# A change to a kernel

A Trainium2 kernel in Tile for eight cores. Each change is traced through the code before it is run; then its result is given, and at the end why.

## The inputs

From the reference program:

~~~python
kernel_name = 'mk_recurrent_d1_jaxref_r4_2a51d3'
~~~

The reference program's inputs, by name, type and shape, before any split over the cores:

~~~text
L0_attn_x: bfloat16 [8, 512, 512]
L0_attn_Wq: bfloat16 [512, 256]
L0_attn_Wk: bfloat16 [512, 256]
L0_attn_Wkg1: bfloat16 [512, 16]
L0_attn_Wkg2: bfloat16 [16, 256]
L0_attn_bkg2: bfloat16 [256]
L0_attn_Wv: bfloat16 [512, 512]
L0_attn_Wg: bfloat16 [512, 512]
L0_attn_bg: bfloat16 [512]
L0_attn_Wo: bfloat16 [512, 512]
L0_attn_ln1_w: bfloat16 [512]
L0_attn_ln2_w: bfloat16 [512]
L0_attn_W1: bfloat16 [512, 1408]
L0_attn_W3: bfloat16 [512, 1408]
L0_attn_W2: bfloat16 [1408, 512]
L0_ffn_U: bfloat16 [8, 512, 64]
L0_ffn_V: bfloat16 [8, 64, 512]
L0_ffn_W1: bfloat16 [512, 512]
L0_ffn_b1: bfloat16 [512]
L0_ffn_W2: bfloat16 [512, 8]
L0_ffn_b2: bfloat16 [8]
~~~

## The kernel

This version passes the check below.

~~~python
import math
import concourse.bass as bass
import concourse.tile as tile
from concourse import mybir
from concourse.replica_groups import get_cc_xor_peer_info
BF = mybir.dt.bfloat16
F32 = mybir.dt.float32
ACT = mybir.ActivationFunctionType
ALU = mybir.AluOpType
AX = mybir.AxisListType
EPS = 1e-5
ET = mybir.EngineType
def input_shard_spec():
    return {"L0_attn_x": (("core_a", "core_b", "hbm"), None, None)}
def kernel(tc, ins, outs):
    nc = tc.nc
    ins = {k: v[tuple(slice(None) for _ in v.shape)] for k, v in ins.items()}
    out = outs[0]
    x = ins["L0_attn_x"]
    pe, act, dve, pool, sp = nc.tensor, nc.scalar, nc.vector, nc.gpsimd, nc.sync
    with (
        tc.tile_pool(name="sb", bufs=1) as sb,
        tc.tile_pool(name="rot", bufs=2) as rot,
        tc.tile_pool(name="ps", bufs=1, space=bass.MemoryType.PSUM) as ps,
    ):
        nxt = {"a": 0, "b": 0}
        def bank(i, shape, dt=F32, name="pb"):
            return ps.tile(shape, dt, name=name, tag="bank%d" % i)
        def psa(shape, dt=F32, name="pa"):
            nxt["a"] += 1
            return bank((nxt["a"] - 1) % 4, shape, dt, name)
        def psb(shape, dt=F32, name="pb"):
            nxt["b"] += 1
            return bank(4 + (nxt["b"] - 1) % 4, shape, dt, name)
        eng = {ET.PE, ET.Activation, ET.DVE, ET.Pool, ET.SP}
        with tc.manual_schedule(engines=eng):
            emit(tc, nc, sb, rot, psa, psb, bank, nxt, ins, out)
def emit(tc, nc, sb, rot, psa, psb, bank, nxt, ins, out):
    pe, act, dve, pool, sp = nc.tensor, nc.scalar, nc.vector, nc.gpsimd, nc.sync
    x = ins["L0_attn_x"]
    act.preload_act_table_set("natural_log_exp_and_others")
    xs = sb.tile([128, 4, 512], BF, name="xs")
    xr = x[0].rearrange("(a p) d -> a p d", p=128)
    for a, e in enumerate((sp, act, sp, act)):
        e.dma_start(out=xs[:, a, :], in_=xr[a])
    def wload(eng, key, k, n):
        t = sb.tile([128, k, n], BF, name="w_" + key)
        eng.dma_start(out=t[:], in_=ins[key].rearrange("(k p) n -> p k n", p=128))
        return t
    pvb = sb.tile([128, 18], BF, name="pvb")
    off = {}
    o = 0
    for key, k in (("L0_attn_ln1_w", 4), ("L0_attn_bkg2", 2), ("L0_ffn_b1", 4), ("L0_attn_bg", 4), ("L0_attn_ln2_w", 4)):
        off[key] = o
        o += k
    def load_vec(eng, key, k):
        eng.dma_start(out=pvb[:, off[key]:off[key] + k], in_=ins[key].rearrange("(k p) -> p k", p=128))
    def pvec(key, i, n=1):
        return pvb[:, off[key] + i:off[key] + i + n]
    wkg1 = sb.tile([128, 4, 32], BF, name="wkg1")
    nc.vector.memset(wkg1[:], 0.0)
    sp.dma_start(out=wkg1[:, :, 0:16], in_=ins["L0_attn_Wkg1"].rearrange("(k p) n -> p k n", p=128))
    wkg2 = sb.tile([128, 256], BF, name="wkg2")
    nc.vector.memset(wkg2[:], 0.0)
    def load_kg2(eng, k):
        eng.dma_start(out=wkg2[32 * k:32 * k + 16, :], in_=ins["L0_attn_Wkg2"])
    load_kg2(act, 0)
    load_kg2(act, 1)
    vn = sb.tile([128, 4, 512], BF, name="vn", tag="tO")
    sp.dma_start(out=vn[:], in_=ins["L0_ffn_V"].rearrange("(a b) r d -> (b r) a d", b=2))
    wv = wload(sp, "L0_attn_Wv", 4, 512)
    wk = wload(sp, "L0_attn_Wk", 4, 256)
    load_kg2(sp, 2)
    load_kg2(sp, 3)
    wq = wload(sp, "L0_attn_Wq", 4, 256)
    load_vec(sp, "L0_ffn_b1", 4)
    b2b = sb.tile([128, 8], BF, name="b2b")
    sp.dma_start(out=b2b[:], in_=ins["L0_ffn_b2"].partition_broadcast(128))
    load_vec(sp, "L0_attn_bg", 4)
    load_vec(sp, "L0_attn_ln2_w", 4)
    wf1 = wload(sp, "L0_ffn_W1", 4, 512)
    wf2 = wload(sp, "L0_ffn_W2", 4, 8)
    wg = wload(sp, "L0_attn_Wg", 4, 512)
    un = sb.tile([128, 4, 8, 64], BF, name="un", tag="tS")
    for a in range(4):
        sp.dma_start(out=un[:, a], in_=ins["L0_ffn_U"][:, a * 128:(a + 1) * 128, :].rearrange("k p r -> p k r"))
    wo = wload(sp, "L0_attn_Wo", 4, 512)
    w1 = wload(sp, "L0_attn_W1", 4, 1408)
    w3 = wload(sp, "L0_attn_W3", 4, 1408)
    w2 = wload(sp, "L0_attn_W2", 11, 512)
    warm = sb.tile([128, 512], BF, name="warm")
    nc.vector.memset(warm[:], 0.0)
    def const(shape, name, dt=BF):
        return sb.tile(shape, dt, name=name)
    cbias = const([128, 5], "cbias", F32)
    for i, val in enumerate((EPS, EPS * EPS, 1.0, math.log(32 ** -0.5), 0.0)):
        pool.memset(cbias[:, i:i + 1], val)
    ident = const([128, 128], "ident")
    pool.memset(ident[:], 0.0)
    pool.affine_select(out=ident[:], in_=ident[:], compare_op=ALU.not_equal, fill=1.0, base=0,
                       pattern=[[-1, 128]], channel_multiplier=1)
    load_vec(pool, "L0_attn_ln1_w", 4)
    load_vec(pool, "L0_attn_bkg2", 2)
    lnw = const([128, 8], "lnw", F32)
    def band(t, val, nb, step, width):
        pool.memset(t, val)
        pool.affine_select(out=t, in_=t, compare_op=ALU.is_ge, fill=0.0, base=0,
                           pattern=[[-step, nb], [0, width]], channel_multiplier=1)
        pool.affine_select(out=t, in_=t, compare_op=ALU.is_ge, fill=0.0, base=step - 1,
                           pattern=[[step, nb], [0, width]], channel_multiplier=-1)
    bk16 = const([128, 8, 32], "bk16")
    band(bk16[:], 1.0, 8, 16, 32)
    pool.tensor_copy(out=lnw[:, 0:4], in_=pvec("L0_attn_ln1_w", 0, 4))
    tmask = const([128, 2, 128], "tmask")
    for hh in range(2):
        pool.tensor_copy(out=tmask[0:64, hh, :], in_=bk16[0:64, 0:4, :].rearrange("p a b -> p (a b)"))
        pool.tensor_copy(out=tmask[64:128, hh, :], in_=bk16[64:128, 4:8, :].rearrange("p a b -> p (a b)"))
    pmask = const([128, 2], "pmask", F32)
    pm4 = const([128, 4, 2], "pm4", F32)
    pool.tensor_copy(out=pm4[:], in_=bk16[:, :, 0].rearrange("p (a b) -> p a b", b=2))
    pool.tensor_tensor(out=pm4[:, 0:2], in0=pm4[:, 0:2], in1=pm4[:, 2:4], op=ALU.add)
    pool.tensor_tensor(out=pmask[:], in0=pm4[:, 0], in1=pm4[:, 1], op=ALU.add)
    cau = const([128, 128], "cau")
    pool.memset(cau[:], 1.0)
    pool.affine_select(out=cau[:], in_=cau[:], compare_op=ALU.is_ge, fill=0.0, base=0,
                       pattern=[[1, 128]], channel_multiplier=-1)
    causal = const([128, 64], "causal")
    pool.tensor_copy(out=causal[0:64, :], in_=cau[0:64, 0:64])
    pool.tensor_copy(out=causal[64:128, :], in_=cau[64:128, 64:128])
    def centre_wv():
        wsum = sb.tile([128, 4, 16, 16], F32, name="wsum", tag="tA")
        wvv = wv[:].rearrange("p k (h d) -> p k h d", d=32)
        pool.tensor_tensor(out=wsum[:], in0=wvv[:, :, :, 0:16], in1=wvv[:, :, :, 16:32], op=ALU.add)
        for n in (8, 4, 2, 1):
            pool.tensor_tensor(out=wsum[:, :, :, 0:n], in0=wsum[:, :, :, 0:n], in1=wsum[:, :, :, n:2 * n], op=ALU.add)
        wmean = sb.tile([128, 4, 16, 1], BF, name="wmean")
        pool.tensor_scalar(out=wmean[:], in0=wsum[:, :, :, 0:1], scalar1=1.0 / 32, scalar2=None, op0=ALU.mult)
        for k in range(4):
            pool.tensor_tensor(out=wvv[:, k], in0=wvv[:, k], in1=wmean[:, k].to_broadcast([128, 16, 32]), op=ALU.subtract)
    nhalf = const([128, 4], "nhalf", F32)
    bd32 = const([128, 4, 32], "bd32")
    var4 = const([128, 32], "var4")
    rs4 = const([128, 6], "rs4")
    rsel = const([128, 4, 32], "rsel")
    sel8 = const([128, 2, 64], "sel8")
    al4 = const([128, 4, 4, 32], "al4")
    def selectors():
        pool.memset(nhalf[:], -0.5)
        pool.tensor_copy(out=lnw[:, 4:8], in_=pvec("L0_attn_ln2_w", 0, 4))
        band(bd32[:], 1.0 / 32.0, 4, 32, 32)
        pool.memset(var4[:], 0.0)
        pool.tensor_copy(out=var4[:, 0:4], in_=bd32[:, :, 0])
        pool.memset(rs4[:], 0.0)
        for g in range(4):
            pool.tensor_tensor(out=rs4[:, 0:4], in0=rs4[:, 0:4], in1=ident[:, 32 * g:32 * g + 4], op=ALU.add)
            pool.tensor_tensor(out=rs4[:, 4:6], in0=rs4[:, 4:6], in1=ident[:, 34 * g:34 * g + 2], op=ALU.add)
        pool.tensor_copy(out=rsel[:], in_=rs4[:, 0:4].unsqueeze(2).to_broadcast([128, 4, 32]))
        pool.tensor_copy(out=sel8[:], in_=rs4[:, 4:6].unsqueeze(2).to_broadcast([128, 2, 64]))
        pool.memset(al4[:], 0.0)
    recv = sb.tile([128, 7, 2048], BF, name="recv")
    fin = sb.tile([128, 4, 512], BF, name="fin", tag="tM")
    units = [(0, 0, 512), (1, 0, 512), (2, 0, 512)] + [(3, c, 256) for c in range(0, 512, 256)]
    with tc.collective(replica_groups=[list(range(8))], shared_outs=[recv[:]], sems=len(units)) as cc:
        compute(locals())
        recv4 = recv[:].rearrange("p r (a d) -> p r a d", a=4)
        for arm in tc.SwitchCoreId([ET.Pool, ET.SP], n=128):
            rank = arm.logical % 8
            if rank == 0:
                cc.wait_entry_barrier(synchronizes=[recv[:]])
            for u, (a, c0, cn) in enumerate(units):
                cs = slice(c0, c0 + cn)
                if rank:
                    info = get_cc_xor_peer_info(arm.logical, rank)
                    cc.remote_dma(recv4[:, rank - 1, a, cs], fin[:, a, cs], remote_sem=cc.sems[u],
                                  pid=info.peer_pid, routing_id=info.peer_routing_id, dma_engine_mask=info.peer_dma_mask)
                else:
                    inc = sum(bin(get_cc_xor_peer_info(arm.logical ^ r, r).peer_dma_mask).count("1") for r in range(1, 8))
                    if c0 == 0 and a < 3:
                        sp.dma_start(out=out[0, a * 128:a * 128 + 128, :], in_=fin[:, a, :])
                    elif u == len(units) - 1:
                        sp.dma_start(out=out[0, a * 128:a * 128 + 128, :], in_=fin[:, a, :])
                    cc.wait_inc(cc.sems[u], inc, acquire=[recv4[:, :, a, cs]])
                    sp.dma_start(out=out[1:8, a * 128:a * 128 + 128, cs].rearrange("r p d -> p r d"), in_=recv4[:, :, a, cs])
def compute(env):
    warm = env["warm"]
    (nc, tc, sb, rot, psa, psb, bank, pvec, units, fin) = (env[k] for k in "nc tc sb rot psa psb bank pvec units fin".split())
    (xs, wkg1, wkg2, wk, wq, wv, wf1, wf2, wg, vn, un, wo, w1, w3, w2) = (
        env[k] for k in "xs wkg1 wkg2 wk wq wv wf1 wf2 wg vn un wo w1 w3 w2".split())
    (cbias, ident, tmask, pmask, causal, b2b, nhalf, var4, rsel, sel8, lnw, al4, selectors) = (
        env[k] for k in "cbias ident tmask pmask causal b2b nhalf var4 rsel sel8 lnw al4 selectors".split())
    pe, act, dve, pool, sp = nc.tensor, nc.scalar, nc.vector, nc.gpsimd, nc.sync
    def proj(p, w, m, src):
        for k in range(4):
            pe.matmul(p[:], lhsT=w[:, k, m * 128:m * 128 + 128], rhs=src[:, k, :], start=k == 0, stop=k == 3)
        return p
    vT = sb.tile([128, 4, 512], BF, name="vT")
    uT = sb.tile([128, 4, 512], BF, name="uT", tag="tD")
    def vT_tr(i):
        p = bank(i, [128, 2, 512], BF, "ptv")
        for d in range(2):
            for a in range(4):
                pe.transpose(p[:, d, a * 128:a * 128 + 128], vn[:, a, (2 * i + d) * 128:(2 * i + d) * 128 + 128], ident[:])
        return p
    xn = sb.tile([128, 4, 512], BF, name="xn")
    hn = sb.tile([128, 4, 512], BF, name="hn", tag="tH")
    xnT = sb.tile([128, 4, 512], BF, name="xnT")
    hT = sb.tile([128, 4, 512], BF, name="hT")
    mv = sb.tile([128, 4, 2], F32, name="mv")
    rr = sb.tile([128, 4, 2], F32, name="rr")
    st = sb.tile([128, 4, 6], F32, name="st")
    def ln_stats(half):
        for a in (2 * half, 2 * half + 1):
            dve.bn_stats(out=st[:, a, :], in_=xs[:, a, :])
        for a in (2 * half, 2 * half + 1):
            dve.bn_aggr(out=mv[:, a, :], in_=st[:, a, :])
        s = slice(2 * half, 2 * half + 2)
        act.activation(out=rr[:, s, 0], in_=mv[:, s, 1], func=ACT.Ln, bias=cbias[:, 0:1], scale=1.0)
        act.activation(out=rr[:, s, 1], in_=mv[:, s, 1], func=ACT.Ln, bias=cbias[:, 1:2], scale=1.0 + EPS)
        act.activation(out=rr[:, s, :], in_=rr[:, s, :], func=ACT.Exp, scale=-0.5)
    def normed(dst, a, i):
        dve.tensor_scalar(out=dst[:, a, :], in0=xs[:, a, :], scalar1=mv[:, a, 0:1], scalar2=rr[:, a, i:i + 1],
                          op0=ALU.subtract, op1=ALU.mult)
    def tr_half(src, half, name, bk=None):
        pt = psb([128, 4, 256], BF, name) if bk is None else bank(bk, [128, 4, 256], BF, name)
        for b in range(2):
            for k in range(4):
                pe.transpose(pt[:, k, b * 128:b * 128 + 128], src[:, 2 * half + b, k * 128:k * 128 + 128], ident[:])
        return pt
    HS = [slice(0, 256), slice(256, 512)]
    wrm = bank(7, [128, 512], F32, "wrm")
    for _ in range(11):
        pe.matmul(wrm[:], lhsT=warm[:, 0:128], rhs=warm[:], start=True, stop=True)
    ln_stats(0)
    ln_stats(1)
    for a in range(4):
        normed(hn, a, 1)
    tq = sb.tile([128, 4], BF, name="tq")
    tqf = sb.tile([128, 4], F32, name="tqf")
    env["centre_wv"]()
    ph = [[None, None], [None, None]]
    def hn_half(half):
        for i in range(2):
            p = ph[half][i] = bank(4 + 2 * half + i, [128, 2, 256], BF, "pth")
            for b in range(2):
                for k in range(2):
                    pe.transpose(p[:, k, b * 128:b * 128 + 128], hn[:, 2 * half + b, (2 * i + k) * 128:(2 * i + k) * 128 + 128], ident[:])
        for k in range(2):
            act.activation(out=hT[:, k, HS[half]], in_=ph[half][0][:, k, :], func=ACT.Copy, scale=lnw[:, k:k + 1])
            dve.tensor_scalar(out=hT[:, 2 + k, HS[half]], in0=ph[half][1][:, k, :], scalar1=lnw[:, 2 + k:3 + k], scalar2=None, op0=ALU.mult)
    hn_half(0)
    dve.reciprocal(out=tqf[:], in_=rr[:, :, 1])
    dve.tensor_tensor(out=tq[:], in0=tqf[:], in1=rr[:, :, 0], op=ALU.mult)
    pv_ = [vT_tr(0)]
    hn_half(1)
    tb = bank(3, [128, 512], F32, "tb")
    for a in range(4):
        pe.matmul(tb[:, a * 128:a * 128 + 128], lhsT=tq[:, a:a + 1].to_broadcast([128, 128]), rhs=ident[:], start=True, stop=True)
    g1 = bank(2, [128, 512], F32, "g1")
    for k in range(4):
        pe.matmul(g1[32 * k:32 * k + 32, :], lhsT=wkg1[:, k, :], rhs=hT[:, k, :], start=True, stop=True, tile_position=(0, 32 * k))
    g1s = sb.tile([128, 512], BF, name="g1s")
    pv_ += [vT_tr(1)]
    dve.tensor_copy(out=vT[:, 0:2, :], in_=pv_[0][:])
    tbs = sb.tile([128, 512], BF, name="tbs", tag="lnv")
    act.copy(out=tbs[:], in_=tb[:])
    act.copy(out=g1s[:], in_=g1[:])
    act.copy(out=vT[:, 2:4, :], in_=pv_[1][:])
    def xnT_ev(half):
        for i in range(2):
            dve.tensor_tensor(out=xnT[:, 2 * i:2 * i + 2, HS[half]], in0=ph[half][i][:],
                              in1=tbs[:, HS[half]].unsqueeze(1).to_broadcast([128, 2, 256]), op=ALU.mult)
    az = sb.tile([128, 2, 512], F32, name="az", tag="tZ")
    mz = sb.tile([128, 2, 512], F32, name="mz", tag="tM")
    G = sb.tile([128, 2, 512], F32, name="G", tag="tG")
    D = sb.tile([128, 2, 512], F32, name="D", tag="tD")
    Gv = G[:].rearrange("p h (c t) -> p h c t", t=64)
    Dv = D[:].rearrange("p h (c t) -> p h c t", t=64)
    eq = sb.tile([128, 2, 512], BF, name="eq")
    ek = sb.tile([128, 2, 512], BF, name="ek")
    dc = sb.tile([128, 2, 7], F32, name="dc")
    pk = [bank(3, [128, 512], F32, "pk")]
    def pk0(ks):
        for k in ks:
            pe.matmul(pk[0][:], lhsT=wk[:, k, 0:128], rhs=hT[:, k, :], start=k == 0, stop=k == 3)
    pk0((0, 1))
    zs = []
    for hh in range(2):
        z = bank(2 - 2 * hh, [128, 512], F32, "z")
        pe.matmul(z[:], lhsT=wkg2[:, hh * 128:hh * 128 + 128], rhs=g1s[:], start=True, stop=True)
        zs.append(z)
    pk0((2, 3))
    def abs_z(hh):
        act.activation(out=az[:, hh, :], in_=zs[hh][:], func=ACT.Abs, bias=pvec("L0_attn_bkg2", hh), scale=1.0)
    def log_z(hh):
        act.activation(out=az[:, hh, :], in_=az[:, hh, :], func=ACT.Exp, scale=-1.0)
        act.activation(out=az[:, hh, :], in_=az[:, hh, :], func=ACT.Ln, bias=cbias[:, 2:3], scale=1.0)
    def m_z(hh):
        dve.tensor_scalar(out=mz[:, hh, :], in0=zs[hh][:], scalar1=pvec("L0_attn_bkg2", hh), scalar2=0.0, op0=ALU.add, op1=ALU.min)
    xnT_ev(0)
    xnT_ev(1)
    abs_z(0)
    m_z(1)
    log_z(0)
    m_z(0)
    abs_z(1)
    log_z(1)
    pk += [proj(bank(5, [128, 512], F32, "pk"), wk, 1, hT)]
    pq = [proj(bank((4, 6)[hh], [128, 512], F32, "pq"), wq, hh, hT) for hh in range(2)]
    for hh in range(2):
        dve.tensor_tensor_scan(out=G[:, hh, :], data0=mz[:, hh, :], data1=az[:, hh, :], initial=0.0,
                               op0=ALU.add, op1=ALU.subtract)
        dve.tensor_tensor(out=Dv[:, hh], in0=Gv[:, hh], in1=Gv[:, hh, :, 31:32].to_broadcast([128, 8, 64]), op=ALU.subtract)
    dve.tensor_tensor(out=dc[:], in0=Gv[:, :, 1:8, 31], in1=Gv[:, :, 0:7, 31], op=ALU.subtract)
    hf = sb.tile([128, 4, 512], BF, name="hf")
    pf = []
    def ffn_mm(m):
        pf.append(proj(bank((7, 1, 0, 2)[m], [128, 512], F32, "pf"), wf1, m, xnT))
    def ffn_act(m):
        act.activation(out=hf[:, m, :], in_=pf[m][:], func=ACT.Relu, bias=pvec("L0_ffn_b1", m), scale=1.0)
    def e_k(hh):
        act.activation(out=ek[:, hh, :], in_=D[:, hh, :], func=ACT.Exp, scale=-1.0 / 16, bias=cbias[:, 3:4])
    def e_q(hh):
        act.activation(out=eq[:, hh, :], in_=D[:, hh, :], func=ACT.Exp, scale=1.0 / 16)
    kt = sb.tile([128, 2, 512], BF, name="kt")
    qt = sb.tile([128, 2, 512], BF, name="qt")
    qm = sb.tile([128, 2, 2, 512], BF, name="qm")
    v = sb.tile([128, 4, 512], BF, name="v")
    def qm0(hh):
        dve.tensor_scalar(out=qm[:, hh, 0, :], in0=qt[:, hh, :], scalar1=pmask[:, 0:1], scalar2=None, op0=ALU.mult)
    def qm1(hh):
        act.activation(out=qm[:, hh, 1, :], in_=qt[:, hh, :], func=ACT.Copy, scale=pmask[:, 1:2])
    def v_mm(a):
        p = bank((7, 6, 5)[a], [128, 512], F32, "pv")
        for k in range(4):
            pe.matmul(p[:], lhsT=hT[:, k, a * 128:a * 128 + 128], rhs=wv[:, k, :], start=k == 0, stop=k == 3)
        return p
    def v_ev(a, p):
        act.copy(out=v[:, a, :], in_=p[:])
    for m in range(4):
        ffn_mm(m)
    e_k(0)
    e_q(0)
    ffn_act(0)
    e_k(1)
    e_q(1)
    act.activation(out=dc[:], in_=dc[:], func=ACT.Exp, scale=1.0 / 16)
    for hh in range(2):
        dve.scalar_tensor_tensor(out=kt[:, hh, :], in0=ek[:, hh, :], scalar=1e30, in1=pk[hh][:], op0=ALU.min, op1=ALU.mult)
    for hh in range(2):
        dve.scalar_tensor_tensor(out=qt[:, hh, :], in0=eq[:, hh, :], scalar=1e30, in1=pq[hh][:], op0=ALU.min, op1=ALU.mult)
        qm0(hh)
    ffn_act(1)
    qm1(0)
    dve.tensor_scalar(out=qm[:, 1, 1, :], in0=qt[:, 1, :], scalar1=pmask[:, 1:2], scalar2=None, op0=ALU.mult)
    ffn_act(2)
    ffn_act(3)
    A = sb.tile([128, 2, 4, 8, 64], BF, name="A", tag="tA")
    T = sb.tile([128, 8, 2, 128], BF, name="T")
    def scores(half):
        banks = [bank(i, [128, 8, 64], F32, "psc") for i in range(4)]
        for hh in range(2):
            for al in range(2):
                a = 2 * half + al
                slot = al * 4 + hh * 2
                for e in range(2):
                    tsl = slice(a * 128 + e * 64, a * 128 + e * 64 + 64)
                    for rg in range(4):
                        r = slice(32 * rg, 32 * rg + 32)
                        pe.matmul(banks[rg][64 * e:64 * e + 64, slot:slot + 2, :], lhsT=kt[r, hh, tsl], rhs=qm[r, hh, :, tsl],
                                  start=True, stop=True, tile_position=(32 * rg, 64 * e))
        return banks
    def A_evac(half, rg, banks):
        dve.tensor_tensor(out=A[:, half, rg], in0=banks[rg][:],
                          in1=causal[:].unsqueeze(1).to_broadcast([128, 8, 64]), op=ALU.mult)
    ktk = sb.tile([128, 4, 256], BF, name="ktk")
    pvs = [v_mm(0)]
    pt = bank(5, [128, 4, 256], BF, "ptk")
    for a in range(4):
        for hh in range(2):
            pe.transpose(pt[:, a, hh * 128:hh * 128 + 128], kt[:, hh, a * 128:a * 128 + 128], ident[:])
    v_ev(0, pvs[0])
    act.copy(out=ktk[:], in_=pt[:])
    banks = scores(0)
    v_ev(1, v_mm(1))
    for rg in range(4):
        A_evac(0, rg, banks)
    lg = bank(4, [128, 4, 8], F32, "plg")
    for a in range(4):
        for m in range(4):
            pe.matmul(lg[:, a, :], lhsT=hf[:, m, a * 128:a * 128 + 128], rhs=wf2[:, m, :], start=m == 0, stop=m == 3)
    v_ev(2, v_mm(2))
    lgs = sb.tile([128, 4, 8], F32, name="lgs")
    sm = sb.tile([128, 4, 1], F32, name="sm")
    dve.tensor_tensor(out=lgs[:], in0=lg[:], in1=b2b[:].unsqueeze(1).to_broadcast([128, 4, 8]), op=ALU.add)
    dve.tensor_reduce(out=sm[:, :, 0], in_=lgs[:], axis=AX.X, op=ALU.max)
    dve.tensor_tensor(out=lgs[:], in0=lgs[:], in1=sm[:].to_broadcast([128, 4, 8]), op=ALU.subtract)
    act.activation(out=lgs[:], in_=lgs[:], func=ACT.Exp)
    ups = [[None, None], [None, None]]
    def states(ah, e, bk):
        ups[e][ah] = bank(bk, [128, 2, 2, 128], F32, "pu")
        for al in range(2):
            a = 2 * ah + al
            if 2 * a + e == 7:
                continue
            for hh in range(2):
                for j in range(2):
                    g = 2 * hh + j
                    pe.matmul(ups[e][ah][64 * j:64 * j + 64, al, hh, :],
                              lhsT=ktk[64 * e:64 * e + 64, a, g * 64:g * 64 + 64],
                              rhs=v[64 * e:64 * e + 64, a, g * 128:g * 128 + 128], start=True, stop=True)
    states(0, 0, 6)
    states(0, 1, 7)
    banks = scores(1)
    p = bank(4, [128, 512], F32, "pv")
    for k in range(4):
        pe.matmul(p[:], lhsT=hT[:, k, 384:512], rhs=wv[:, k, :], start=k == 0, stop=k == 3)
    act.preload_act_table_set("silu_and_others")
    v_ev(3, p)
    states(1, 0, 5)
    states(1, 1, 4)
    def U(c):
        return ups[c % 2][c // 4][:, (c // 2) % 2]
    P = [sb.tile([128, 2, 128], F32, name="P%d" % i) for i in range(3)]
    dcm = [sb.tile([128, 4, 2, 128], F32, name="dcm0", tag="tO"), sb.tile([128, 3, 2, 128], F32, name="dcm1", tag="tM")]
    for c in range(7):
        pool.tensor_tensor(out=dcm[c // 4][:, c % 4], in0=tmask[:], in1=dc[:, :, c:c + 1].to_broadcast([128, 2, 128]), op=ALU.mult)
    selectors()
    def chain_T(c):
        pool.tensor_tensor(out=T[:, c + 1], in0=P[c % 3][:], in1=dcm[c // 4][:, c % 4], op=ALU.mult)
    def chain_P(c):
        for hh in range(2):
            dve.scalar_tensor_tensor(out=P[(c + 1) % 3][:, hh], in0=P[c % 3][:, hh], scalar=dc[:, hh, c:c + 1], in1=U(c + 1)[:, hh],
                                     op0=ALU.mult, op1=ALU.add)
    soft = [lambda: dve.tensor_reduce(out=sm[:, :, 0], in_=lgs[:], axis=AX.X, op=ALU.add),
            lambda: dve.reciprocal(out=sm[:], in_=sm[:]),
            lambda: dve.tensor_tensor(out=al4[:, :, :, 0:8], in0=lgs[:].unsqueeze(2).to_broadcast([128, 4, 4, 8]),
                                      in1=sm[:].unsqueeze(3).to_broadcast([128, 4, 4, 8]), op=ALU.mult)]
    sg = sb.tile([128, 4, 512], BF, name="sg", tag="tG")
    def gate(g):
        p = proj(bank(g % 2, [128, 512], F32, "pg"), wg, g, hT)
        act.activation(out=sg[:, g, :], in_=p[:], func=ACT.Silu, bias=pvec("L0_attn_bg", g), scale=1.0)
    dve.tensor_copy(out=P[0][:], in_=U(0))
    for c in range(7):
        chain_T(c)
        if c < 6:
            chain_P(c)
        if soft:
            soft.pop(0)()
        if c < 4:
            A_evac(1, c, banks)
    ob = [[bank(4 * e + 2 + j, [128, 2, 4, 64], F32, "po") for j in range(2)] for e in range(2)]
    def inter(a):
        for e in range(2):
            c = 2 * a + e
            if c == 0:
                continue
            for hh in range(2):
                for j in range(2):
                    first = hh == 0 and c in (1, 2)
                    pe.matmul(ob[e][j][:, hh, a, :], lhsT=T[64 * j:64 * j + 64, c, hh, :],
                              rhs=qt[64 * j:64 * j + 64, hh, c * 64:c * 64 + 64],
                              start=first, stop=False, skip_group_check=True)
    def av(a):
        for rg in range(4):
            for hh in range(2):
                for par in range(2):
                    head = hh * 8 + rg * 2 + par
                    jg = head % 4
                    pair = (head // 4) % 2
                    slot = (a % 2) * 4 + hh * 2 + par
                    for e in range(2):
                        pe.matmul(ob[e][pair][32 * jg:32 * jg + 32, hh, a, :],
                                  lhsT=v[64 * e:64 * e + 64, a, head * 32:head * 32 + 32],
                                  rhs=A[64 * e:64 * e + 64, a // 2, rg, slot, :],
                                  start=False, stop=True, skip_group_check=True, tile_position=(64 * e, 32 * jg))
    alT = sb.tile([128, 512], BF, name="alT")
    unv = un[:].rearrange("p a k r -> p a (k r)")
    vxs = sb.tile([128, 4, 512], BF, name="vxs", tag="tH")
    ab = sb.tile([128, 4, 512], BF, name="ab", tag="tE")
    def vx_mm(q):
        return proj(bank((0, 1, 4, 5)[q], [128, 512], F32, "pvx"), vT, q, xnT)
    def vx_ev(q, pa):
        dve.tensor_tensor(out=vxs[:, q, :], in0=pa[:], in1=ab[:, q, :], op=ALU.mult)
    gate(0)
    gate(1)
    gate(2)
    inter(0)
    inter(1)
    av(0)
    gate(3)
    pat = bank(4, [128, 512], BF, "pat")
    for a in range(4):
        pe.transpose(pat[:, a * 128:a * 128 + 128], al4[:, a].rearrange("p g k -> p (g k)"), ident[:])
    dve.tensor_copy(out=alT[:], in_=pat[:])
    av(1)
    for q in range(4):
        p = bank((5, 0, 1, 4)[q], [128, 512], BF, "ptu")
        for a in range(4):
            pe.transpose(p[:, a * 128:a * 128 + 128], unv[:, a, q * 128:q * 128 + 128], ident[:])
        dve.tensor_copy(out=uT[:, q, :], in_=p[:])
    inter(2)
    for q in range(4):
        p = bank((5, 0, 1, 4)[q], [128, 512], F32, "pab")
        pe.matmul(p[:], lhsT=sel8[32 * q:32 * q + 32].rearrange("p a b -> p (a b)"), rhs=alT[32 * q:32 * q + 32, :], start=True, stop=True,
                  tile_position=(32 * q, 0))
        act.copy(out=ab[:, q, :], in_=p[:])
    act.preload_act_table_set("natural_log_exp_and_others")
    for a in range(4):
        normed(xn, a, 0)
    inter(3)
    vx_ev(0, vx_mm(0))
    av(2)
    av(3)
    sq = sb.tile([128, 4, 512], BF, name="sq", tag="tS")
    w = sb.tile([128, 4, 512], BF, name="w", tag="tO")
    def perm(t, e, j):
        return t[:].rearrange("p (h j) (a e t) -> p j e h a t", j=2, e=2, t=64)[:, j, e]
    def sq_op(e, j):
        act.activation(out=perm(sq, e, j), in_=ob[e][j][:], func=ACT.Square)
    def w_op(e, j):
        dve.tensor_tensor(out=perm(w, e, j), in0=ob[e][j][:], in1=perm(sg, e, j), op=ALU.mult)
    sq_op(0, 0)
    w_op(1, 0)
    sq_op(0, 1)
    w_op(1, 1)
    sq_op(1, 0)
    sq_op(1, 1)
    vx_ev(1, vx_mm(1))
    vx_ev(2, vx_mm(2))
    vx_ev(3, vx_mm(3))
    w_op(0, 0)
    w_op(0, 1)
    pvar = bank(0, [128, 512], F32, "pvar")
    for g in range(4):
        pe.matmul(pvar[32 * g:32 * g + 32, :], lhsT=var4[:], rhs=sq[:, g, :], start=True, stop=True, tile_position=(0, 32 * g))
    lnv = sb.tile([128, 512], F32, name="lnv", tag="lnv")
    rstd = sb.tile([128, 512], BF, name="rstd")
    act.activation(out=lnv[:], in_=pvar[:], func=ACT.Ln, bias=cbias[:, 0:1], scale=1.0)
    act.activation(out=rstd[:], in_=lnv[:], func=ACT.Exp, scale=-0.5)
    act.preload_act_table_set("silu_and_others")
    gff = sb.tile([128, 4, 512], BF, name="gff", tag="tG")
    ccx = sb.tile([128, 4, 512], F32, name="ccx", tag="tA")
    x1 = sb.tile([128, 4, 512], F32, name="x1")
    xn2 = sb.tile([128, 4, 512], BF, name="xn2", tag="tO")
    h2T = sb.tile([128, 4, 512], BF, name="h2T", tag="tS")
    ms = sb.tile([128, 4], F32, name="ms")
    r2 = sb.tile([128, 4], F32, name="r2")
    def u_mm(a):
        p = bank((1, 4, 5, 2)[a], [128, 512], F32, "puo")
        for q in range(4):
            pe.matmul(p[:], lhsT=vxs[:, q, a * 128:a * 128 + 128], rhs=uT[:, q, :], start=q == 0, stop=q == 3)
        return p
    def u_act(a, p):
        act.activation(out=gff[:, a, :], in_=p[:], func=ACT.Silu)
    def wo_out(a):
        p = bank((5, 0, 1, 4)[a], [128, 512], F32, "pwo")
        for g in range(4):
            pe.matmul(p[:], lhsT=og[:, g, a * 128:a * 128 + 128], rhs=wo[:, g, :], start=g == 0, stop=g == 3)
        dve.tensor_tensor(out=x1[:, a, :], in0=p[:], in1=xn[:, a, :], op=ALU.add)
        junk = rot.tile([128, 512], BF, name="junk")
        act.activation(out=junk[:], in_=x1[:, a, :], func=ACT.Square, scale=512 ** -0.5, accum_out=ms[:, a:a + 1])
    def ln2(a):
        dve.tensor_scalar(out=ms[:, a:a + 1], in0=ms[:, a:a + 1], scalar1=EPS, scalar2=None, op0=ALU.add)
        pool.tensor_tensor(out=r2[:, a:a + 1], in0=ms[:, a:a + 1], in1=nhalf[:, 0:1], op=ALU.pow)
    def ln2_apply(a):
        dve.tensor_scalar(out=xn2[:, a, :], in0=x1[:, a, :], scalar1=r2[:, a:a + 1], scalar2=None, op0=ALU.mult)
    def h2_half(half):
        pt = tr_half(xn2, half, "pt2", 6 + half)
        for k in range(4):
            dve.tensor_scalar(out=h2T[:, k, HS[half]], in0=pt[:, k, :], scalar1=lnw[:, 4 + k:5 + k], scalar2=None, op0=ALU.mult)
    og = sb.tile([128, 4, 512], BF, name="og", tag="tZ")
    pu0 = u_mm(0)
    env["nxt"]["a"] = 0
    env["nxt"]["b"] = 0
    prb = []
    for g in range(4):
        p = bank((2, 3, 6, 7)[g], [128, 512], F32, "prb")
        pe.matmul(p[:], lhsT=rsel[32 * g:32 * g + 32].rearrange("p a b -> p (a b)"), rhs=rstd[32 * g:32 * g + 32, :], start=True, stop=True,
                  tile_position=(32 * g, 0))
        prb.append(p)
    for hs in HS:
        for g in range(4):
            dve.tensor_tensor(out=og[:, g, hs], in0=prb[g][:, hs], in1=w[:, g, hs], op=ALU.mult)
    u_act(0, pu0)
    u_act(1, u_mm(1))
    wo_out(0)
    wo_out(1)
    ln2(0)
    ln2(1)
    ln2_apply(0)
    ln2_apply(1)
    wo_out(2)
    wo_out(3)
    u_act(2, u_mm(2))
    h2_half(0)
    u_act(3, u_mm(3))
    ln2(2)
    ln2(3)
    ln2_apply(2)
    ln2_apply(3)
    for a in range(4):
        pool.tensor_tensor(out=ccx[:, a, :], in0=x1[:, a, :], in1=gff[:, a, :], op=ALU.mult)
        pool.tensor_tensor(out=ccx[:, a, :], in0=ccx[:, a, :], in1=xs[:, a, :], op=ALU.add)
    hm = sb.tile([128, 11, 512], BF, name="hm")
    def up(t0, n, per):
        ts = slice(t0, t0 + n)
        for m0 in range(0, 11, per):
            if t0 == 0 and m0 == 2:
                h2_half(1)
            nm = min(per, 11 - m0)
            p = psa([128, 2, per, n], F32, "pw13")
            for i, wt in enumerate((w1, w3)):
                for mi in range(nm):
                    m = m0 + mi
                    for k in range(4):
                        pe.matmul(p[:, i, mi, :], lhsT=wt[:, k, m * 128:m * 128 + 128], rhs=h2T[:, k, ts], start=k == 0, stop=k == 3)
            s1 = rot.tile([128, 2, 128] if per == 2 else [128, 1, 256], BF, name="s1")
            act.activation(out=s1[:, 0:nm], in_=p[:, 0, 0:nm], func=ACT.Silu)
            dve.tensor_tensor(out=hm[:, m0:m0 + nm, ts], in0=p[:, 1, 0:nm], in1=s1[:, 0:nm], op=ALU.mult)
    def down(u, pieces=1):
        a, c0, cn = units[u]
        n = cn // pieces
        for i in range(pieces):
            cs = slice(c0 + i * n, c0 + i * n + n)
            p = psb([128, 512], F32, "pw2")
            for m in range(11):
                pe.matmul(p[:, 0:n], lhsT=hm[:, m, a * 128:a * 128 + 128], rhs=w2[:, m, cs], start=m == 0, stop=m == 10)
            y = rot.tile([128, 512], F32, name="y")
            dve.tensor_tensor(out=y[:, 0:n], in0=p[:, 0:n], in1=gff[:, a, cs], op=ALU.mult)
            dve.tensor_tensor(out=fin[:, a, cs], in0=y[:, 0:n], in1=ccx[:, a, cs], op=ALU.add)
    up(0, 256, 1)
    down(0)
    down(1)
    up(256, 128, 2)
    down(2)
    up(384, 128, 2)
    down(3)
    down(4, 2)
~~~

## The check

Each version is built for the chip and then run in the instruction-level simulator with its race detector on. The run must end, and the outputs must be finite and agree with the reference within bounds. A version can fail by a data race, a semaphore race, a deadlock, NaN or inf, wrong values, a read of memory that it has not written, or a refusal by the build. The simulator fills memory that was never written with NaN and refuses most reads of bytes that still belong to an earlier tile. Tile gives a tile its slot at its first write; tiles of one tag take their slots in the order in which the code first writes them, while other ready work may be reordered; a deadlock over slots is found when the kernel is built.

## Change 1, to the kernel above

~~~diff
--- before.py
+++ after.py
@@ -66,8 +66,7 @@
         eng.dma_start(out=wkg2[32 * k:32 * k + 16, :], in_=ins["L0_attn_Wkg2"])
     load_kg2(act, 0)
     load_kg2(act, 1)
-    vn = sb.tile([128, 4, 512], BF, name="vn", tag="tO")
-    sp.dma_start(out=vn[:], in_=ins["L0_ffn_V"].rearrange("(a b) r d -> (b r) a d", b=2))
+    vT = sb.tile([128, 4, 512], BF, name="vT")
     wv = wload(sp, "L0_attn_Wv", 4, 512)
     wk = wload(sp, "L0_attn_Wk", 4, 256)
     load_kg2(sp, 2)
@@ -85,9 +84,10 @@
     for a in range(4):
         sp.dma_start(out=un[:, a], in_=ins["L0_ffn_U"][:, a * 128:(a + 1) * 128, :].rearrange("k p r -> p k r"))
     wo = wload(sp, "L0_attn_Wo", 4, 512)
+    sp.dma_start_transpose(out=vT[:], in_=ins["L0_ffn_V"].rearrange("k r d -> (k r) d"))
     w1 = wload(sp, "L0_attn_W1", 4, 1408)
-    w3 = wload(sp, "L0_attn_W3", 4, 1408)
-    w2 = wload(sp, "L0_attn_W2", 11, 512)
+    w3 = sb.tile([128, 4, 1408], BF, name="w3")
+    w2 = sb.tile([128, 11, 512], BF, name="w2")
     warm = sb.tile([128, 512], BF, name="warm")
     nc.vector.memset(warm[:], 0.0)
     def const(shape, name, dt=BF):
@@ -160,8 +160,10 @@
     recv = sb.tile([128, 7, 2048], BF, name="recv")
     fin = sb.tile([128, 4, 512], BF, name="fin", tag="tM")
     units = [(0, 0, 512), (1, 0, 512), (2, 0, 512)] + [(3, c, 256) for c in range(0, 512, 256)]
+    body = compute(locals())
+    next(body)
     with tc.collective(replica_groups=[list(range(8))], shared_outs=[recv[:]], sems=len(units)) as cc:
-        compute(locals())
+        next(body, None)
         recv4 = recv[:].rearrange("p r (a d) -> p r a d", a=4)
         for arm in tc.SwitchCoreId([ET.Pool, ET.SP], n=128):
             rank = arm.logical % 8
@@ -175,31 +177,21 @@
                                   pid=info.peer_pid, routing_id=info.peer_routing_id, dma_engine_mask=info.peer_dma_mask)
                 else:
                     inc = sum(bin(get_cc_xor_peer_info(arm.logical ^ r, r).peer_dma_mask).count("1") for r in range(1, 8))
-                    if c0 == 0 and a < 3:
-                        sp.dma_start(out=out[0, a * 128:a * 128 + 128, :], in_=fin[:, a, :])
-                    elif u == len(units) - 1:
+                    if c0 == 0:
                         sp.dma_start(out=out[0, a * 128:a * 128 + 128, :], in_=fin[:, a, :])
                     cc.wait_inc(cc.sems[u], inc, acquire=[recv4[:, :, a, cs]])
                     sp.dma_start(out=out[1:8, a * 128:a * 128 + 128, cs].rearrange("r p d -> p r d"), in_=recv4[:, :, a, cs])
 def compute(env):
     warm = env["warm"]
     (nc, tc, sb, rot, psa, psb, bank, pvec, units, fin) = (env[k] for k in "nc tc sb rot psa psb bank pvec units fin".split())
-    (xs, wkg1, wkg2, wk, wq, wv, wf1, wf2, wg, vn, un, wo, w1, w3, w2) = (
-        env[k] for k in "xs wkg1 wkg2 wk wq wv wf1 wf2 wg vn un wo w1 w3 w2".split())
+    (xs, wkg1, wkg2, wk, wq, wv, wf1, wf2, wg, vT, un, wo, w1, w3, w2) = (
+        env[k] for k in "xs wkg1 wkg2 wk wq wv wf1 wf2 wg vT un wo w1 w3 w2".split())
     (cbias, ident, tmask, pmask, causal, b2b, nhalf, var4, rsel, sel8, lnw, al4, selectors) = (
         env[k] for k in "cbias ident tmask pmask causal b2b nhalf var4 rsel sel8 lnw al4 selectors".split())
     pe, act, dve, pool, sp = nc.tensor, nc.scalar, nc.vector, nc.gpsimd, nc.sync
     def proj(p, w, m, src):
         for k in range(4):
             pe.matmul(p[:], lhsT=w[:, k, m * 128:m * 128 + 128], rhs=src[:, k, :], start=k == 0, stop=k == 3)
-        return p
-    vT = sb.tile([128, 4, 512], BF, name="vT")
-    uT = sb.tile([128, 4, 512], BF, name="uT", tag="tD")
-    def vT_tr(i):
-        p = bank(i, [128, 2, 512], BF, "ptv")
-        for d in range(2):
-            for a in range(4):
-                pe.transpose(p[:, d, a * 128:a * 128 + 128], vn[:, a, (2 * i + d) * 128:(2 * i + d) * 128 + 128], ident[:])
         return p
     xn = sb.tile([128, 4, 512], BF, name="xn")
     hn = sb.tile([128, 4, 512], BF, name="hn", tag="tH")
@@ -250,7 +242,6 @@
     hn_half(0)
     dve.reciprocal(out=tqf[:], in_=rr[:, :, 1])
     dve.tensor_tensor(out=tq[:], in0=tqf[:], in1=rr[:, :, 0], op=ALU.mult)
-    pv_ = [vT_tr(0)]
     hn_half(1)
     tb = bank(3, [128, 512], F32, "tb")
     for a in range(4):
@@ -259,12 +250,9 @@
     for k in range(4):
         pe.matmul(g1[32 * k:32 * k + 32, :], lhsT=wkg1[:, k, :], rhs=hT[:, k, :], start=True, stop=True, tile_position=(0, 32 * k))
     g1s = sb.tile([128, 512], BF, name="g1s")
-    pv_ += [vT_tr(1)]
-    dve.tensor_copy(out=vT[:, 0:2, :], in_=pv_[0][:])
     tbs = sb.tile([128, 512], BF, name="tbs", tag="lnv")
     act.copy(out=tbs[:], in_=tb[:])
     act.copy(out=g1s[:], in_=g1[:])
-    act.copy(out=vT[:, 2:4, :], in_=pv_[1][:])
     def xnT_ev(half):
         for i in range(2):
             dve.tensor_tensor(out=xnT[:, 2 * i:2 * i + 2, HS[half]], in0=ph[half][i][:],
@@ -344,6 +332,11 @@
     e_k(1)
     e_q(1)
     act.activation(out=dc[:], in_=dc[:], func=ACT.Exp, scale=1.0 / 16)
+    uT = sb.tile([128, 4, 512], BF, name="uT", tag="tD")
+    for a in range(4):
+        sp.dma_start_transpose(out=uT[:, :, a * 128:a * 128 + 128], in_=un[:, a].rearrange("p k r -> p (k r)"))
+    for key, t in (("L0_attn_W3", w3), ("L0_attn_W2", w2)):
+        sp.dma_start(out=t[:], in_=env["ins"][key].rearrange("(k p) n -> p k n", p=128))
     for hh in range(2):
         dve.scalar_tensor_tensor(out=kt[:, hh, :], in0=ek[:, hh, :], scalar=1e30, in1=pk[hh][:], op0=ALU.min, op1=ALU.mult)
     for hh in range(2):
@@ -474,11 +467,10 @@
                                   rhs=A[64 * e:64 * e + 64, a // 2, rg, slot, :],
                                   start=False, stop=True, skip_group_check=True, tile_position=(64 * e, 32 * jg))
     alT = sb.tile([128, 512], BF, name="alT")
-    unv = un[:].rearrange("p a k r -> p a (k r)")
     vxs = sb.tile([128, 4, 512], BF, name="vxs", tag="tH")
     ab = sb.tile([128, 4, 512], BF, name="ab", tag="tE")
     def vx_mm(q):
-        return proj(bank((0, 1, 4, 5)[q], [128, 512], F32, "pvx"), vT, q, xnT)
+        return proj(bank((5, 0, 1, 4)[q], [128, 512], F32, "pvx"), vT, q, xnT)
     def vx_ev(q, pa):
         dve.tensor_tensor(out=vxs[:, q, :], in0=pa[:], in1=ab[:, q, :], op=ALU.mult)
     gate(0)
@@ -494,12 +486,6 @@
     dve.tensor_copy(out=alT[:], in_=pat[:])
     av(1)
     for q in range(4):
-        p = bank((5, 0, 1, 4)[q], [128, 512], BF, "ptu")
-        for a in range(4):
-            pe.transpose(p[:, a * 128:a * 128 + 128], unv[:, a, q * 128:q * 128 + 128], ident[:])
-        dve.tensor_copy(out=uT[:, q, :], in_=p[:])
-    inter(2)
-    for q in range(4):
         p = bank((5, 0, 1, 4)[q], [128, 512], F32, "pab")
         pe.matmul(p[:], lhsT=sel8[32 * q:32 * q + 32].rearrange("p a b -> p (a b)"), rhs=alT[32 * q:32 * q + 32, :], start=True, stop=True,
                   tile_position=(32 * q, 0))
@@ -507,9 +493,10 @@
     act.preload_act_table_set("natural_log_exp_and_others")
     for a in range(4):
         normed(xn, a, 0)
+    inter(2)
     inter(3)
+    av(2)
     vx_ev(0, vx_mm(0))
-    av(2)
     av(3)
     sq = sb.tile([128, 4, 512], BF, name="sq", tag="tS")
     w = sb.tile([128, 4, 512], BF, name="w", tag="tO")
@@ -538,6 +525,7 @@
     act.activation(out=lnv[:], in_=pvar[:], func=ACT.Ln, bias=cbias[:, 0:1], scale=1.0)
     act.activation(out=rstd[:], in_=lnv[:], func=ACT.Exp, scale=-0.5)
     act.preload_act_table_set("silu_and_others")
+    yield
     gff = sb.tile([128, 4, 512], BF, name="gff", tag="tG")
     ccx = sb.tile([128, 4, 512], F32, name="ccx", tag="tA")
     x1 = sb.tile([128, 4, 512], F32, name="x1")
@@ -545,15 +533,16 @@
     h2T = sb.tile([128, 4, 512], BF, name="h2T", tag="tS")
     ms = sb.tile([128, 4], F32, name="ms")
     r2 = sb.tile([128, 4], F32, name="r2")
-    def u_mm(a):
-        p = bank((1, 4, 5, 2)[a], [128, 512], F32, "puo")
-        for q in range(4):
+    def u_mm(a, p=None, qs=range(4)):
+        if p is None:
+            p = bank((1, 5, 4, 2)[a], [128, 512], F32, "puo")
+        for q in qs:
             pe.matmul(p[:], lhsT=vxs[:, q, a * 128:a * 128 + 128], rhs=uT[:, q, :], start=q == 0, stop=q == 3)
         return p
     def u_act(a, p):
         act.activation(out=gff[:, a, :], in_=p[:], func=ACT.Silu)
     def wo_out(a):
-        p = bank((5, 0, 1, 4)[a], [128, 512], F32, "pwo")
+        p = bank((4, 0, 1, 5)[a], [128, 512], F32, "pwo")
         for g in range(4):
             pe.matmul(p[:], lhsT=og[:, g, a * 128:a * 128 + 128], rhs=wo[:, g, :], start=g == 0, stop=g == 3)
         dve.tensor_tensor(out=x1[:, a, :], in0=p[:], in1=xn[:, a, :], op=ALU.add)
@@ -570,6 +559,7 @@
             dve.tensor_scalar(out=h2T[:, k, HS[half]], in0=pt[:, k, :], scalar1=lnw[:, 4 + k:5 + k], scalar2=None, op0=ALU.mult)
     og = sb.tile([128, 4, 512], BF, name="og", tag="tZ")
     pu0 = u_mm(0)
+    pu1 = u_mm(1, None, (0, 1))
     env["nxt"]["a"] = 0
     env["nxt"]["b"] = 0
     prb = []
@@ -582,7 +572,7 @@
         for g in range(4):
             dve.tensor_tensor(out=og[:, g, hs], in0=prb[g][:, hs], in1=w[:, g, hs], op=ALU.mult)
     u_act(0, pu0)
-    u_act(1, u_mm(1))
+    u_act(1, u_mm(1, pu1, (2, 3)))
     wo_out(0)
     wo_out(1)
     ln2(0)
~~~

### Trace

1. Hunks in order.
 - `vn` (tag `tO`) and its load go; `vT` is created in `emit`.
 - `sp.dma_start_transpose` fills `vT` from `L0_ffn_V`. `w3` and `w2` become bare tiles, loaded later.
 - `compute` becomes a generator: the first `next(body)` runs before `tc.collective`, the second inside it.
 - Row 3 of `out[0]` is stored at unit 3 instead of unit 4.
 - `vT_tr`, its two banks (0 and 1) and the copies go.
 - `uT` (tag `tD`) is created after `e_q(1)`, filled by four SBUF-to-SBUF transposes on SP, followed by the `w3`/`w2` loads.
 - The PE transposes into `ptu` go. `vx_mm` banks become (5,0,1,4). `inter(2)` and `av(2)` move.
 - `u_mm` banks become (1,5,4,2) with `u_mm(1)` split; `wo_out` banks become (4,0,1,5).

2. Does `vT` hold the same layout? The old code put V row `a*128+b*64+r`, column `d*128+p`, at `vT[p, d, a*128+b*64+r]`. The new input `"k r d -> (k r) d"` is [512, 512], with row `k*64+r`. Since k = 2a+b, the row number is the same. A transpose into [128, 4, 512] with the column split as (block, partition) yields `vT[p, q, row] = V[row, q*128+p]`. The count fits: 512×512 = 128×4×512. The Trainium skill does not state how a three-dimensional output is ordered; block-major columns are the reading that fits, and it remains a residual risk.

3. `uT[:, :, a*128:a*128+128]` is [128, 4, 128]; its source `un[:, a]`, merged as `p (k r)`, is [128, 512] with contiguous 64-element runs. The old result was `uT[p, q, a*128+n] = un[n, a, q*128+p]`, and the same column split gives that for a = 0, 1 and 3 alike.

4. Legality: the DMA page of the Trainium skill asks that a transpose go through SP or ACT, write SBUF, use 2-byte elements, have a partition dim that is a multiple of 16, and be 32-byte aligned. Here: SP, SBUF, BF, 128 partitions, and output column offsets of 0, 256, 512 and 768 bytes. There is no accumulate and no cast. All five sit on SP alone, so two transposing streams never exist.

5. Could transposes overlap remote writes? The hang page of the Trainium skill names transposes in flight with remote writes as dangerous. All five are issued in the first generator part, before `with tc.collective`. The sends of `fin` follow `down`, whose data depends through `gff` on `uT` and `vT`, so a core's own transposes have landed before it sends. For core 0 as receiver, peers might be earlier; the collective is entered only after the transposes in program order. How the entry signal is implemented is not printed.

6. Generator mechanics: `compute(locals())` captures `ins`, `vT`, `w3`, `w2`, `centre_wv` and `nxt`, all defined above that line; `cc` is never read by `compute`. The single `yield` is in the body itself, not in a nested function. `next(body, None)` absorbs the ending. Locals such as `w`, `vxs` and `xn` persist across the yield.

7. Tag `tD`: first writes are `D` by DVE in the scan loop, then `uT` by SP. `D`'s last readers are `e_k(1)` and `e_q(1)`, both printed before the transposes; `dc` reads `Gv`. The SP queue stalls until then. Is a cycle possible? Ahead of the stall on SP are all the loads that `D` needs (`xs`, `wkg1`, `wk`, `wg`, `wo`, `w1`); behind it are only `w3` and `w2`, first read in `up` and `down`. `e_q(1)` needs neither, so the stall ends.

8. Tag `tS`: `un`, `sq`, `h2T`. `sq` now waits for the four SP transposes instead of PE. Their wait is on `D`, which does not depend on `sq`. Tag `tO` now starts with `dcm0`, then `w`, then `xn2`; dropping a first occupant leaves the maximum at 4096 bytes. `w3` is 4×1408×2 and `w2` 11×512×2 bytes, as before, so space does not grow.

9. Waits removed with `vT_tr`: banks 0 and 1 had been held by `ptv`. Bank 0 is now first used by `z` of hh=1, bank 1 by `pf` m=1. `vT` is read only by `vx_mm`, whose matmuls follow the DMA's write through the tile dependency. The `un` load is four DMAs, each covering `un[:, a]`, matching each transpose's source.

10. Accumulation in `ob`: `first = hh == 0 and c in (1, 2)` still fires in `inter(0)` (e=1) and `inter(1)` (e=0), both before `av(0)`. Moving `inter(2)` next to `inter(3)` keeps it before `av(2)`, and slices a=2, 3 first meet clear bits in `inter`. No other tile takes banks 2, 3, 6 or 7 before `sq_op` and `w_op`; `vx_mm(0)` between `av(2)` and `av(3)` writes bank 5.

11. Banks (5,0,1,4): `pab` q and `pvx` q share a bank, and `ab` is copied by ACT before reuse. Then `pvar` takes 0 after `vx_ev(1)`, `pu0` takes 1 after `vx_ev(2)`, `pu1` takes 5 after `vx_ev(0)`. All `vx_ev` precede in DVE order, with no back edge.

12. Split `u_mm(1)`: q=0 starts and q=1 adds in bank 5; `prb` uses 2, 3, 6 and 7, so no start clears bank 5. Then q=2, 3 with stop at 3. Next, `wo_out` 0..3 take 4, 0, 1, 5; bank 1 waits for `u_act(0)`, bank 5 for `u_act(1)`, both earlier on ACT and independent of `wo_out`. `u_mm(2)` takes 4 after `wo_out(0)`'s add, and `u_mm(3)` takes 2 after the `og` multiplies. Each wait points backwards.

13. Store change: at u=3, `fin[:, 3, :]` is read whole, needing both pieces of `down(4, 2)`. Those run before the switch, through `next(body, None)`, and on core 0 they need nothing from SP's later waits. Each `out[0]` row block is stored once; semaphore increments are untouched.

14. Weighing: no certain fault appears. The riskiest new access is the SBUF-to-SBUF transpose into `uT`, closed for ordering by its place after `e_q(1)` and for overlap with this core's own sends by `yield` before the collective. What remains is whether the builder accepts the three-dimensional output. The forecast is a pass.

Verdict before the run: it passes the check (chance of passing: 77 in 100).

### Result

The version passed the check.

## Why change 1 passed

A near version failed with a data race:

~~~text
   bass_rust.RaceCondition: Serialization hazard on a cycle of cores: each core sends the next a remote DMA, all can be in flight at once, and on each core one crossbar transpose can be in flight together with the DMA that arrives and the one it sends.
   core 0 > core 1: I-198 (complete once core 1's semaphore $255 >= 16); core 1's transpose I-375 (complete once core 1's semaphore $110 >= 64)
   core 1 > core 0: I-198 (complete once core 0's semaphore $255 >= 14); core 0's transpose I-375 (complete once core 0's semaphore $110 >= 64)
~~~

From that version to this one:

~~~diff
--- before.py
+++ after.py
@@ -161,6 +161,8 @@
     fin = sb.tile([128, 4, 512], BF, name="fin", tag="tM")
     units = [(0, 0, 512), (1, 0, 512), (2, 0, 512)] + [(3, c, 256) for c in range(0, 512, 256)]
+    body = compute(locals())
+    next(body)
     with tc.collective(replica_groups=[list(range(8))], shared_outs=[recv[:]], sems=len(units)) as cc:
-        compute(locals())
+        next(body, None)
         recv4 = recv[:].rearrange("p r (a d) -> p r a d", a=4)
         for arm in tc.SwitchCoreId([ET.Pool, ET.SP], n=128):
@@ -524,4 +526,5 @@
     act.activation(out=rstd[:], in_=lnv[:], func=ACT.Exp, scale=-0.5)
     act.preload_act_table_set("silu_and_others")
+    yield
     gff = sb.tile([128, 4, 512], BF, name="gff", tag="tG")
     ccx = sb.tile([128, 4, 512], F32, name="ccx", tag="tA")
~~~

The easiest place to break is the first stretch of `compute`, which now issues `sp.dma_start_transpose(out=uT...)` four times. The near version has the same transposes but calls `compute(locals())` inside `with tc.collective(...)`. Its run failed on a cycle of cores 0 and 1: each one's I-198 to the other could be in flight together with that core's transpose I-375.

I-198 is not named in the code. It likely belongs to opening the collective, because the printed `cc.remote_dma` sends of `fin` all go to core 0, while the message also shows core 0 sending to core 1. I-375 is likely one of the `uT` transposes: the `vT` transpose is issued before the collective in both versions.

The lines that differ are `body = compute(locals())` and `next(body)` before the collective, `next(body, None)` inside it, and `yield` after the `act.preload_act_table_set` that follows `rstd`. They put every transpose ahead of the collective in program order, so Tile can hold a core's sends until its own transposes have finished.

The deciding rule is in the message and on the Trainium skill's page on debugging hangs: a cycle of cores needs, on each core, one transpose in flight with both the arriving and the departing write. A peer's signal may still arrive during a transpose, but the departing half is gone. That page reports a measured DMA hang on trn2 for such overlap. The near version on a chip: not run.

The trace in hindsight. The forecast was right. Steps 5 and 14 decided it, by placing the transposes before the collective through `yield`. Step 5 left the entry signal unexamined: "How the entry signal is implemented is not printed". That is likely the write the near version's message names. Step 5 is also wrong that "All five are issued in the first generator part": the `vT` transpose is issued in `emit`, before the generator starts, and only the four into `uT` are in that part. All five still precede the collective.

Step 7 is false twice. "all the loads that `D` needs (`xs`, `wkg1`, `wk`, `wg`, `wo`, `w1`)": computing `D` uses no `wk`, `wg`, `wo` or `w1` (`wk` matters only because `pk0((0, 1))` stands ahead of `z` in PE's order), and the list omits `wkg2`, which `z` multiplies. "behind it are only `w3` and `w2`": SP also issues the `out` stores later. The conclusion that the stall ends still holds.

The pass settles, for the simulator, the doubt in steps 2 and 14 about three-dimensional transpose outputs.

To carry over. When DMA transposes are added to a kernel with a collective, check whether its remote signals as well as its data sends can be in flight with them, and whether the transposes are issued before the collective opens.
